# A change to a kernel

A Trainium2 kernel in Tile for eight cores. Each change is traced through the code before it is run; then its result is given, and at the end why.

## The inputs

From the reference program:

~~~python
kernel_name = 'mk_adaln_d1_jaxref_r8_0e0a1a'
~~~

The reference program's inputs, by name, type and shape, before any split over the cores:

~~~text
L0_attn_hidden_states: bfloat16 [32, 256, 128]
L0_attn_w_q: bfloat16 [32, 128]
L0_attn_w_k: bfloat16 [32, 128]
L0_attn_w_v: bfloat16 [32, 128]
L0_attn_w_o: bfloat16 [128, 32]
L0_attn_gate: bfloat16 [1]
L0_attn_memory: bfloat16 [32, 32]
L0_attn_memory_norm: bfloat16 [32]
L0_ffn_w_gate: bfloat16 [8, 128]
L0_ffn_W1: bfloat16 [8, 128, 512]
L0_ffn_b1: bfloat16 [8, 512]
L0_ffn_W2: bfloat16 [8, 512, 128]
L0_ffn_b2: bfloat16 [8, 128]
L0_c: bfloat16 [32, 128]
L0_wmod: bfloat16 [128, 768]
~~~

## The kernel

This version passes the check below. Lines that stand in the diff are not repeated here, as marked.

~~~python
# ... lines 1 to 5 stand in the diff
F32 = mybir.dt.float32
BF = mybir.dt.bfloat16
ALU = mybir.AluOpType
ACTF = mybir.ActivationFunctionType
AX = mybir.AxisListType
POOL = mybir.EngineType.Pool
SP = mybir.EngineType.SP
P = 128
LN_EPS = 1e-5
EPS = 1e-6
E = 8
def input_shard_spec():
    ax = ("core_a", "core_b", "hbm")
    return {"L0_attn_hidden_states": (ax, None, None), "L0_c": (ax, None)}
def route_to_root(arm):
    rank = arm.logical % 8
    base = arm.logical - rank
    phys = [logical_to_physical_core_id(base + r, arm.node_id_4) for r in range(8)]
    masks = [get_dma_mask_from_physical(p, phys[0]) for p in phys]
    root = PhysicalAddress.from_phys(phys[0], node_id=arm.node_id_4)
    return rank, root, masks[rank], sum(bin(m).count("1") for m in masks)
def kernel(tc, ins, outs):
    nc = tc.nc
    out = outs[0]
    x_d = ins["L0_attn_hidden_states"]
    with (
# ... lines 32 to 37 stand in the diff
        banks = [stack.enter_context(tc.psum_pool(name=f"bank{i}", bufs=1)) for i in range(8)]
        def ps(shape, dtype, name, bank):
            return banks[bank].tile(shape, dtype, name=name, tag="t")
        xv = x_d[:, :, :].rearrange("b (p j) d -> p b (j d)", j=2)
        x_sb = [cp.tile([P, 2, 256], BF, name=f"x_sb{ph}") for ph in range(2)]
        wst = cp.tile([96, P], BF, name="wst")
        wmod = cp.tile([P, 768], BF, name="wmod")
        c_sb = cp.tile([4, P], BF, name="c_sb")
        ident = cp.tile([P, P], BF, name="ident")
        mask = cp.tile([P, 2, 64], BF, name="mask")
        mem32 = cp.tile([32, 33], BF, name="mem32")
        wo4 = cp.tile([P, 4, 32], BF, name="wo4")
# ... lines 50 to 56 stand in the diff
            nc.sync.dma_start(out=x_sb[0][:, b], in_=xv[:, b])
        nc.scalar.dma_start(out=c_sb[:], in_=ins["L0_c"][:, :])
        nc.scalar.dma_start(out=wmod[:], in_=ins["L0_wmod"][:, :])
        nc.scalar.preload_act_table(ACTF.Exp)
        nc.scalar.dma_start(out=gate_bc[:], in_=ins["L0_attn_gate"][:].unsqueeze(0).to_broadcast([P, 1]))
        nc.sync.dma_start(out=wst[0:32], in_=ins["L0_attn_w_q"][:, :])
        nc.sync.dma_start(out=wst[32:64], in_=ins["L0_attn_w_k"][:, :])
        nc.sync.dma_start(out=wst[64:96], in_=ins["L0_attn_w_v"][:, :])
        nc.sync.dma_start(out=x_sb[1][:], in_=xv[:, 2:4])
# ... lines 66 to 75 stand in the diff
        nc.gpsimd.dma_start(out=mem32[:, 32:33], in_=ins["L0_attn_memory_norm"][:].unsqueeze(1))
        nc.gpsimd.dma_start(out=mem32[:, 0:32], in_=ins["L0_attn_memory"][:, :])
        nc.vector.memset(mask[:], 1.0)
        mhalf = cp.tile([P, 4], F32, name="mhalf")
        nc.vector.memset(mhalf[:], -0.5)
        bmask = cp.tile([P, 4, P], BF, name="bmask")
        nc.vector.memset(bmask[:], 0.0)
        for g in range(4):
            nc.vector.memset(bmask[32 * g:32 * g + 32, g, :], 1.0)
        ones32 = cp.tile([32, 32], BF, name="ones32")
        nc.vector.memset(ones32[:], 1.0)
        am = [cp.tile([P, 2, 4, 2, 64], BF, name=f"am{ph}") for ph in range(2)]
        v1 = [cp.tile([P, 2, 2, 33], BF, name=f"v1{ph}") for ph in range(2)]
        for ph in range(2):
            nc.vector.memset(v1[ph][:, :, :, 32:33], 1.0)
        wog = cp.tile([P, 4, 2, P], BF, name="wog")
        nc.vector.memset(wog[:], 0.0)
        def stats(mv, src, lo, hi):
            st = wp.tile([P, 4, 6], F32, name="st")
            for g in range(lo, hi):
                nc.vector.bn_stats(out=st[:, g], in_=src(g))
            for g in range(lo, hi):
                nc.vector.bn_aggr(out=mv[:, g], in_=st[:, g])
        def rsqrt(rs, mv, lo, hi):
            ve = wp.tile([P, 4], F32, name="ve")
            nc.vector.tensor_scalar_add(ve[:, lo:hi], mv[:, lo:hi, 1], LN_EPS)
            nc.gpsimd.tensor_tensor(out=rs[:, lo:hi], in0=ve[:, lo:hi], in1=mhalf[:, lo:hi], op=ALU.pow)
        def moments(name):
            return cp.tile([P, 4, 2], F32, name="mv" + name), cp.tile([P, 4], F32, name="rs" + name)
        def x_tile(ph):
            return lambda g: x_sb[ph][:, g // 2, (g % 2) * P:(g % 2 + 1) * P]
        def normalize(eng, dst, src, mv, rs, g):
            eng.tensor_scalar(out=dst[:, g], in0=src(g), scalar1=mv[:, g, 0:1], scalar2=rs[:, g:g + 1],
                              op0=ALU.subtract, op1=ALU.mult)
        def transposes(n, bb, name, bank):
            t_ps = ps([P, 2, P], BF, name, bank)
            for j in range(2):
                nc.tensor.transpose(t_ps[:, j], n[:, 2 * bb + j], ident[:])
            return t_ps
        def modulate(h, t_ps, ph, i, bb, act):
            b = 2 * ph + bb
            dst, src = h[:, bb], t_ps[:]
            if i == 0:
                dst = dst.rearrange("d a q -> d (a q)").rearrange("d (h j q) -> d j h q", h=2, j=2)
                src = src.rearrange("d j (h q) -> d j h q", h=2)
            if act:
                nc.scalar.activation(out=dst, in_=src, func=ACTF.Identity, scale=modT[:, i + 1, b:b + 1], bias=modT[:, i, b:b + 1])
            else:
# ... lines 124 to 134 stand in the diff
            mb = mask[:].unsqueeze(1).to_broadcast([P, 2, 2, 64])
            for k, (hk, hq) in enumerate(((0, 0), (1, 1))):
                nc.vector.tensor_tensor(out=am[ph][:, hk, :, hq].rearrange("p (b j) q -> p b j q", b=2),
                                        in0=a[2 * k][:].rearrange("p (b j) q -> p b j q", b=2), in1=mb, op=ALU.mult)
            if eng is nc.scalar:
                nc.scalar.copy(out=am[ph][:, 0, :, 1], in_=a[1][:])
            else:
                eng.tensor_copy(out=am[ph][:, 0, :, 1], in_=a[1][:])
        def readout(ph, pr, bank):
            mn = ps([P, 2, 4, 33], F32, "mn", bank)
            nc.tensor.matmul(mn[:, 0], lhsT=pr[0][:], rhs=memB[:], start=True, stop=True)
            for g in range(4):
                for hh in range(2):
                    nc.tensor.matmul(mn[:, 1, g], lhsT=am[ph][:, hh, g], rhs=v1[ph][:, hh, g // 2], start=hh == 0, stop=hh == 1)
            return mn
        def combine(mn):
            dn = wp.tile([P, 2, 4], F32, name="dn")
            nc.vector.tensor_scalar_max(dn[:], mn[:, :, :, 32], EPS)
            rd = wp.tile([P, 2, 4], F32, name="rd")
            nc.vector.reciprocal(rd[:], dn[:])
            cmb = wp.tile([P, 4, 2, 32], BF, name="cmb")
            nc.vector.tensor_tensor(out=cmb[:].rearrange("p g t e -> p t g e"), in0=mn[:, :, :, 0:32],
                                    in1=rd[:].unsqueeze(3).to_broadcast([P, 2, 4, 32]), op=ALU.mult)
            return cmb
        def residual_start(ph, bks):
            x2 = []
            for bb in range(2):
                x2_ps = ps([P, 2, P], F32, "x2", bks[bb])
                nc.tensor.matmul(x2_ps[:], lhsT=ident[:], rhs=x_sb[ph][:, bb], start=True, stop=False)
                x2.append(x2_ps)
            return x2
        def residual_T(cmb, bank):
            ct_ps = ps([P, 2, P], BF, "ct_ps", bank)
            for bb in range(2):
                nc.tensor.transpose(ct_ps[:, bb], cmb[:, 2 * bb:2 * bb + 2].rearrange("p j t e -> p (j t e)"), ident[:])
            return ct_ps
        def residual_copy(ct_ps):
            ct = wp.tile([P, 2, P], BF, name="ct")
            nc.vector.tensor_copy(out=ct[:], in_=ct_ps[:])
# ... lines 174 to 180 stand in the diff
                nc.tensor.matmul(lg_ps[:, g], lhsT=h2[:, g // 2, g % 2], rhs=wgT[:], start=True, stop=True)
            return lg_ps
        def router(lg_ps):
            lg = wp.tile([P, 4, E], F32, name="lg")
            nc.vector.tensor_copy(out=lg[:], in_=lg_ps[:])
            t8 = wp.tile([P, 4, 8], F32, name="t8")
            for g in range(4):
                nc.vector.max(out=t8[:, g], in_=lg[:, g])
            dl = wp.tile([P, 4, E], F32, name="dl")
            nc.vector.tensor_tensor(out=dl[:], in0=lg[:], in1=t8[:, :, 0:1].to_broadcast([P, 4, E]), op=ALU.subtract)
            cw = wp.tile([P, 4, E], F32, name="cw")
            nc.vector.tensor_tensor(out=cw[:], in0=lg[:], in1=t8[:, :, 1:2].to_broadcast([P, 4, E]), op=ALU.is_ge)
            yield
            th = wp.tile([P, 4, E], F32, name="th")
            nc.scalar.activation(out=th[:], in_=dl[:], func=ACTF.Tanh, scale=0.5)
            yield
            nc.vector.tensor_scalar(out=th[:], in0=th[:], scalar1=-0.5, scalar2=0.5, op0=ALU.mult, op1=ALU.add)
            er = wp.tile([P, 4, E], F32, name="er")
            nc.vector.reciprocal(er[:], th[:])
            nc.vector.tensor_scalar_add(er[:], er[:], -1.0)
            yield
            se = wp.tile([P, 4], F32, name="se")
            nc.vector.reduce_sum(out=se[:], in_=er[:], axis=AX.X)
            nc.vector.tensor_tensor(out=cw[:], in0=cw[:], in1=er[:], op=ALU.mult)
            ri = wp.tile([P, 4], F32, name="ri")
            nc.vector.reciprocal(ri[:], se[:])
            nc.vector.tensor_tensor(out=cw[:], in0=cw[:], in1=ri[:].unsqueeze(2).to_broadcast([P, 4, E]), op=ALU.mult)
            cwb = wp.tile([P, 4, E], BF, name="cwb")
# ... lines 209 to 238 stand in the diff
                                     start=True, stop=True, tile_position=(0, 32 * g))
                nc.tensor.matmul(kp[64 * bb:64 * bb + 64], lhsT=wT[:, 32:96], rhs=h[:, bb],
                                 start=True, stop=True, tile_position=(0, 64 * bb))
            for bb in range(2):
                for hh in range(2):
                    nc.tensor.matmul(vp[:, hh, bb], lhsT=h[:, bb, hh].rearrange("d j q -> d (j q)"), rhs=wT[:, 96:128],
                                     start=True, stop=True)
            yield
# ... lines 247 to 267 stand in the diff
        ns_ps = ps([32, 1], F32, "ns_ps", 1)
        nc.tensor.matmul(ns_ps[:], lhsT=ones32[:], rhs=mem32[:, 32:33], start=True, stop=True)
        mvA, rsA = moments("A")
        stats(mvA, x_tile(0), 0, 2)
        rsqrt(rsA, mvA, 0, 2)
        hc = cp.tile([P, 4], F32, name="hc")
        nc.vector.tensor_scalar_mul(hc[:], cT_ps[:], 0.5)
        th_c = cp.tile([P, 4], F32, name="th_c")
        nc.scalar.activation(out=th_c[:], in_=hc[:], func=ACTF.Tanh)
        stats(mvA, x_tile(0), 2, 4)
        rsqrt(rsA, mvA, 2, 4)
        silT = cp.tile([P, 4], BF, name="silT")
        nc.vector.scalar_tensor_tensor(out=silT[:], in0=th_c[:], scalar=1.0, in1=hc[:], op0=ALU.add, op1=ALU.mult)
        modT_ps = ps([P, 5, 4], F32, "modT_ps", 2)
        for i, j in enumerate((0, 1, 3, 4, 2)):
            nc.tensor.matmul(modT_ps[:, i], lhsT=wmod[:, j * P:(j + 1) * P], rhs=silT[:], start=True, stop=True)
        n1A = wp.tile([P, 4, P], BF, name="n1")
        for g in range(2):
            normalize(nc.vector, n1A, x_tile(0), mvA, rsA, g)
        tA0 = transposes(n1A, 0, "hT_ps", 3)
        modT = cp.tile([P, 4, 4], F32, name="modT")
        nc.vector.tensor_copy(out=modT[:, 0::2], in_=modT_ps[:, 0:4:2])
        nc.vector.tensor_scalar_add(modT[:, 1::2], modT_ps[:, 1:4:2], 1.0)
        hA = wp.tile([P, 2, 2, P], BF, name="hT")
        modulate(hA, tA0, 0, 0, 0, True)
        for g in range(2, 4):
            normalize(nc.vector, n1A, x_tile(0), mvA, rsA, g)
        wT_ps = ps([P, 96], BF, "wT_ps", 4)
        nc.tensor.transpose(wT_ps[:], wst[:], ident[0:96, 0:96])
        tA1 = transposes(n1A, 1, "hT_ps", 5)
        wT = cp.tile([P, P], BF, name="wT")
        nc.vector.tensor_copy(out=wT[:, 0:64], in_=wT_ps[:, 0:64])
        nc.vector.tensor_copy(out=wT[:, 64:128], in_=wT_ps[:, 32:96])
        modulate(hA, tA1, 0, 0, 1, False)
        tg = cp.tile([P, 1], F32, name="tg")
        nc.scalar.activation(out=tg[:], in_=gate_bc[:], func=ACTF.Tanh, scale=0.5)
        gaa = cp.tile([P, 4], F32, name="gaa")
        nc.scalar.activation(out=gaa[:], in_=modT_ps[:, 4], func=ACTF.Abs, scale=2.0)
        gas = cp.tile([P, 4], F32, name="gas")
        nc.vector.tensor_scalar(out=gas[:], in0=modT_ps[:, 4], scalar1=0.0, scalar2=-0.5, op0=ALU.is_ge, op1=ALU.add)
        rep32 = cp.tile([32, 4, 32], BF, name="rep32")
        nc.gpsimd.tensor_copy(out=rep32[:], in_=ident[0:32, 0:32].unsqueeze(1).to_broadcast([32, 4, 32]))
        gl = cp.tile([P, 1], F32, name="gl")
        nc.gpsimd.tensor_scalar(out=gl[:], in0=tg[:], scalar1=-0.5, scalar2=0.5, op0=ALU.mult, op1=ALU.add)
        sg = cp.tile([P, 1], F32, name="sg")
        nc.gpsimd.tensor_scalar(out=sg[:], in0=tg[:], scalar1=0.5, scalar2=0.5, op0=ALU.mult, op1=ALU.add)
        gaT = cp.tile([P, 4], F32, name="gaT")
        nc.vector.scalar_tensor_tensor(out=gaT[:], in0=gaa[:], scalar=0.5, in1=gas[:], op0=ALU.max, op1=ALU.mult)
        gm = cp.tile([32, 1], F32, name="gm")
        nc.vector.scalar_tensor_tensor(out=gm[:], in0=ns_ps[:], scalar=EPS, in1=sg[0:32], op0=ALU.is_ge, op1=ALU.mult)
        nc.gpsimd.tensor_scalar_mul(mem32[:, 0:32], mem32[:, 0:32], gm[:])
        nc.gpsimd.affine_select(out=mask[:], in_=mask[:], compare_op=ALU.is_ge, fill=0.0, base=63,
# ... lines 320 to 356 stand in the diff
            nc.tensor.transpose(wog_ps[:, b], woG[:, b], ident[:])
# ... lines 358 to 368 stand in the diff
        ct_ps = residual_T(cmbA, 2)
        ctA = residual_copy(ct_ps)
        residual(0, ctA, x2A)
        normalize(nc.gpsimd, n1B, x_tile(1), mvB, rsB, 3)
        for g in range(3):
            normalize(nc.vector, n1B, x_tile(1), mvB, rsB, g)
        for bb in range(2):
            modulate(hB, transposes(n1B, bb, "hT_ps", (0, 3)[bb]), 1, 0, bb, True)
        mv2A, rs2A = moments("2A")
# ... lines 378 to 384 stand in the diff
        n2A = wp.tile([P, 4, P], BF, name="n2")
        h2A = wp.tile([P, 2, 2, P], BF, name="h2T")
        for g in range(2):
            normalize(nc.vector, n2A, x2f(x2A), mv2A, rs2A, g)
        t20 = transposes(n2A, 0, "h2T_ps", 1)
        for g in range(2, 4):
            normalize(nc.vector, n2A, x2f(x2A), mv2A, rs2A, g)
        t21 = transposes(n2A, 1, "h2T_ps", 2)
# ... lines 393 to 403 stand in the diff
            def finish_projection():
                next(pB)
                st["pB"] = next(pB)
            def start_router(ph):
                v["r"] = router(v["lg"])
                next(v["r"])
            def end_router(ph):
                st["cw"][ph], v["cwb"] = next(v["r"])
# ... lines 412 to 417 stand in the diff
                g4n = cp.tile([4, P], F32, name="g4n")
                nc.vector.tensor_scalar(out=g4n[:], in0=g4_ps[:], scalar1=-0.25, scalar2=None, op0=ALU.min)
                g4s = cp.tile([4, P], F32, name="g4s")
                nc.vector.tensor_scalar(out=g4s[:], in0=g4_ps[:], scalar1=0.0, scalar2=None, op0=ALU.is_ge)
                g4p = cp.tile([4, P], F32, name="g4p")
                nc.vector.scalar_tensor_tensor(out=g4p[:], in0=g4_ps[:], scalar=0.25, in1=g4s[:], op0=ALU.max, op1=ALU.mult)
                nc.gpsimd.tensor_scalar(out=g4s[:], in0=g4s[:], scalar1=-1.0, scalar2=1.0, op0=ALU.mult, op1=ALU.add)
# ... lines 425 to 435 stand in the diff
            n2B = wp.tile([P, 4, P], BF, name="n2")
            h2B = wp.tile([P, 2, 2, P], BF, name="h2T")
            st["h2"][1] = h2B
            return [
                (0, finish_projection),
                (1, lambda: x2_copy(0, x2A)),
                (1, lambda: put("lg", lambda: logits(h2A, 6))),
                (2, lambda: start_router(0)),
                (3, lambda: next(v["r"])),
                (3, lambda: put("a", lambda: scores(st["pB"], (5, 7, 6)))),
                (4, lambda: next(v["r"])),
                (5, lambda: end_router(0)),
                (6, lambda: masked(1, v["a"], nc.vector)),
                (8, lambda: put("mn", lambda: readout(1, st["pB"], 5))),
                (9, lambda: put("cT", lambda: bias_T(v["cwb"], 7))),
                (10, lambda: put("cmb", lambda: combine(v["mn"]))),
# ... lines 452 to 466 stand in the diff
                (23, lambda: modulate(h2B, v["t1"], 1, 2, 1, False)),
                (25, lambda: put("lg", lambda: logits(h2B, 7))),
                (26, lambda: start_router(1)),
# ... lines 470 to 483 stand in the diff
        def prepare(eng, ph, bb):
            fo = wp.tile([P, 2, P], F32, name="fo")
            gs_ = slice(2 * bb, 2 * bb + 2)
            eng.tensor_tensor(out=fo[:], in0=acc[ph][:, gs_], in1=gb[:, 2 * ph + bb].unsqueeze(1).to_broadcast([P, 2, P]), op=ALU.mult)
# ... lines 488 to 505 stand in the diff
                              pid=root.pnc, routing_id=root.rid, dma_engine_mask=mask_)
                if rank == 0:
                    cc.wait_inc(cc.sems[b], arrivals, acquire=[every[:, b]])
                    nc.sync.dma_start(out=ov[b], in_=every[:, b])
        with tc.collective(replica_groups=[list(range(8))], shared_outs=[every[:]], sems=4) as cc:
            steps = [(ph, e, c, (0, 1)) for ph in range(2) for e in range(E) for c in range(4)][:-4]
            steps += [(1, E - 1, c, (bb,)) for bb in range(2) for c in range(4)]
            hps, gs, yps = {}, {}, {}
# ... lines 514 to 519 stand in the diff
                nc.tensor.matmul(hps[k][:, tiles(k)], lhsT=w1[:, e, c::4],
                                 rhs=st["h2"][ph][:].rearrange("d b j p -> d (b j) p")[:, tiles(k)], start=True, stop=True)
            def gelu(k):
                ph, e, c, bbs = steps[k]
                gs[k] = gp.tile([P, 4, P], BF, name="g")
                nc.scalar.activation(out=gs[k][:, tiles(k)], in_=hps.pop(k)[:, tiles(k)], func=ACTF.Gelu, bias=b1T[:, c, e:e + 1])
            def layer2(k):
                ph, e, c, bbs = steps[k]
                if c == 0:
                    yps[ph, e, bbs] = ps([P, 4, P], F32, "yp", 3 + (8 * ph + e + bbs[0]) % 2)
# ... lines 530 to 536 stand in the diff
                yp = yps[ph, e, (0, 1)]
                for g in gr:
# ... lines 539 to 566 stand in the diff
                    ship(cc, 1, 0, yps[1, E - 1, (0,)])
            layer2(n - 1)
            ship(cc, 1, 1, yps[1, E - 1, (1,)])
~~~

## The check

Each version is built for the chip and then run in the instruction-level simulator with its race detector on. The run must end, and the outputs must be finite and agree with the reference within bounds. A version can fail by a data race, a semaphore race, a deadlock, NaN or inf, wrong values, a read of memory that it has not written, or a refusal by the build. The simulator fills memory that was never written with NaN and refuses most reads of bytes that still belong to an earlier tile. Tile gives a tile its slot at its first write; tiles of one tag take their slots in the order in which the code first writes them, while other ready work may be reordered; a deadlock over slots is found when the kernel is built.

## Change 1, to the kernel above

~~~diff
--- before.py
+++ after.py
@@ -1,5 +1,6 @@
 from contextlib import ExitStack
 from concourse import bass, mybir
+from concourse.bass import MemoryType
 from concourse.libnrt import PhysicalAddress
 from concourse.masks import make_identity
 from concourse.replica_groups import get_dma_mask_from_physical, logical_to_physical_core_id
@@ -32,6 +33,7 @@
         tc.sbuf_pool(name="const", bufs=1) as cp,
         tc.sbuf_pool(name="work", bufs=2) as wp,
         tc.sbuf_pool(name="gel", bufs=8) as gp,
+        tc.tile_pool(name="dram", bufs=1, space=MemoryType.DRAM) as dp,
         ExitStack() as stack,
         tc.manual_schedule(),
     ):
@@ -50,7 +52,7 @@
         gate_bc = cp.tile([P, 1], BF, name="gate_bc")
         wg_sb = cp.tile([E, P], BF, name="wg_sb")
         b1_sb = cp.tile([E, 512], BF, name="b1_sb")
-        b2_sb = cp.tile([E, P], BF, name="b2_sb")
+        b2_sb = cp.tile([32, 4, P], BF, name="b2_sb")
         w1 = cp.tile([P, E, 512], BF, name="w1")
         w2 = cp.tile([P, E, 4, P], BF, name="w2")
         for b in range(2):
@@ -66,10 +68,12 @@
         nc.sync.dma_start(out=wo4[:], in_=ins["L0_attn_w_o"][:, :].unsqueeze(1).to_broadcast([P, 4, 32]))
         nc.sync.dma_start(out=wg_sb[:], in_=ins["L0_ffn_w_gate"][:, :])
         nc.sync.dma_start(out=b1_sb[:], in_=ins["L0_ffn_b1"][:, :])
-        nc.sync.dma_start(out=b2_sb[:], in_=ins["L0_ffn_b2"][:, :])
         for lo, hi in ((0, 1), (1, 2), (2, 4), (4, 8)):
             nc.sync.dma_start(out=w1[:, lo:hi], in_=ins["L0_ffn_W1"][lo:hi].rearrange("e d h -> d e h"))
             nc.sync.dma_start(out=w2[:, lo:hi], in_=ins["L0_ffn_W2"][lo:hi].rearrange("e (p c) d -> p e c d", c=4))
+        nc.gpsimd.memset(b2_sb[:], 0.0)
+        for g in range(4):
+            nc.sync.dma_start(out=b2_sb[E * g:E * g + E, g], in_=ins["L0_ffn_b2"][:, :])
         nc.vector.memset(ident[:], 1.0)
         nc.gpsimd.affine_select(out=ident[:], in_=ident[:], compare_op=ALU.is_equal, fill=0.0, base=0,
                                 pattern=[[-1, P]], channel_multiplier=1)
@@ -124,11 +128,14 @@
                 nc.vector.tensor_scalar(out=dst, in0=src, scalar1=modT[:, i + 1, b:b + 1], scalar2=modT[:, i, b:b + 1],
                                         op0=ALU.mult, op1=ALU.add)
         def scores(pr, bks):
-            qs, qB, ks = pr
+            qs, ks = pr
             a = []
             for bank, (hk, hq) in zip(bks, ((0, 0), (0, 1), (1, 1))):
                 t = ps([P, 4, 64], F32, "a", bank)
-                nc.tensor.matmul(t[:], lhsT=ks[:, hk], rhs=qB[:, :, 64 * hq:64 * hq + 64], start=True, stop=True)
+                for g in range(4):
+                    r = slice(32 * g, 32 * g + 32)
+                    nc.tensor.matmul(t[:, g], lhsT=ks[r, hk], rhs=qs[r, 64 * hq:64 * hq + 64], start=True, stop=True,
+                                     tile_position=(32 * g, 0))
                 a.append(t)
             return a
         def masked(ph, a, eng):
@@ -174,7 +181,7 @@
             return ct
         def residual(ph, ct, x2):
             for bb in range(2):
-                nc.tensor.matmul(x2[bb][:], lhsT=ct[:, bb], rhs=wog[:, 2 * ph + bb], start=False, stop=True)
+                nc.tensor.matmul(x2[bb][:], lhsT=ct[:, bb], rhs=wog[:, 2 * ph + bb], start=ph == 1, stop=True)
         def logits(h2, bank):
             lg_ps = ps([P, 4, E], F32, "lg_ps", bank)
             for g in range(4):
@@ -209,30 +216,27 @@
             nc.gpsimd.tensor_copy(out=cwb[:], in_=cw[:])
             yield cw, cwb
         def bias_T(cwb, bank):
-            cwT_ps = ps([E, 4, P], BF, "cwT_ps", bank)
-            for g in range(4):
-                nc.tensor.transpose(cwT_ps[:, g], cwb[:, g], ident[:])
+            cwT_ps = ps([32, P], BF, "cwT_ps", bank)
+            nc.tensor.transpose(cwT_ps[:], cwb[:].rearrange("p g e -> p (g e)"), ident[:])
             return cwT_ps
         def bias_copy(cwT_ps):
-            cwT = wp.tile([E, 4, P], BF, name="cwT")
+            cwT = wp.tile([32, P], BF, name="cwT")
             nc.vector.tensor_copy(out=cwT[:], in_=cwT_ps[:])
             return cwT
         def bias_mm(cwT, bank):
             bb_ps = ps([P, 4, P], F32, "bb_ps", bank)
-            for g in range(4):
-                nc.tensor.matmul(bb_ps[:, g], lhsT=cwT[:, g], rhs=b2_sb[:], start=True, stop=True)
+            nc.tensor.matmul(bb_ps[:], lhsT=cwT[:], rhs=b2_sb[:], start=True, stop=True)
             return bb_ps
         def bias_fold(bb_ps, ph, x2s):
             t = wp.tile([P, 2, 2, P], F32, name="gbb")
             gv = gb[:, 2 * ph:2 * ph + 2].unsqueeze(2).to_broadcast([P, 2, 2, P])
             nc.vector.tensor_tensor(out=t[:], in0=bb_ps[:].rearrange("p (b j) d -> p b j d", b=2), in1=gv, op=ALU.mult)
             nc.gpsimd.tensor_tensor(out=x2s[:], in0=x2s[:], in1=t[:], op=ALU.add)
-        def project(ph, hs, qbank, kbank):
+        def project(ph, hs, qbank, kbank, vbank):
             h = hs[:].rearrange("d b a q -> d b (a q)").rearrange("d b (h j q) -> d b h j q", h=2, j=2)
             qp = ps([P, P], F32, "qp", qbank)
-            kv = ps([P, 384], F32, "kv", kbank)
-            kp = kv[:, 0:256].rearrange("p (h s) -> p h s", h=2)
-            vp = kv[:, 256:384].rearrange("p (h b e) -> p h b e", h=2, b=2)
+            kp = ps([P, 2, P], F32, "kp", kbank)
+            vp = ps([P, 2, 2, 32], F32, "vp", vbank)
             for bb in range(2):
                 for g in (2 * bb, 2 * bb + 1):
                     nc.tensor.matmul(qp[32 * g:32 * g + 32], lhsT=wT[:, 0:32], rhs=h[:, g // 2, :, g % 2],
@@ -247,21 +251,22 @@
             qe = wp.tile([P, P], F32, name="qe")
             nc.vector.tensor_scalar_min(qe[:], qp[:], 0.0)
             ke = wp.tile([P, 2, P], F32, name="ke")
-            nc.scalar.activation(out=ke[:], in_=kp, func=ACTF.Relu, scale=-1.0)
+            nc.scalar.activation(out=ke[:], in_=kp[:], func=ACTF.Relu, scale=-1.0)
             nc.scalar.activation(out=qe[:], in_=qe[:], func=ACTF.Exp)
             nc.scalar.activation(out=ke[:], in_=ke[:], func=ACTF.Exp, scale=-1.0)
             yield
+            nc.vector.tensor_scalar_mul(v1[ph][:, :, :, 0:32], vp[:], gl[:])
+            yield
             qs = cp.tile([P, P], BF, name=f"qs{ph}")
             nc.vector.scalar_tensor_tensor(out=qs[:], in0=qp[:], scalar=0.0, in1=qe[:], op0=ALU.max, op1=ALU.add)
-            qB = cp.tile([P, 4, P], BF, name=f"qB{ph}")
-            qeng = nc.gpsimd if ph else nc.vector
-            qeng.tensor_tensor(out=qB[:], in0=qs[:].unsqueeze(1).to_broadcast([P, 4, P]), in1=bmask[:], op=ALU.mult)
             ks = cp.tile([P, 2, P], BF, name=f"ks{ph}")
             for hh in range(2):
                 nc.vector.scalar_tensor_tensor(out=ks[:, hh], in0=kp[:, hh], scalar=0.0, in1=ke[:, hh], op0=ALU.max, op1=ALU.add)
-            yield
-            nc.vector.tensor_scalar_mul(v1[ph][:, :, :, 0:32], vp, gl[:])
-            yield qs, qB, ks
+            yield qs, ks
+        def warm(n, bank, cols=256):
+            d = ps([P, cols], F32, "warm", bank)
+            for _ in range(n):
+                nc.tensor.matmul(d[:], lhsT=ident[:], rhs=bmask[:].rearrange("p g k -> p (g k)")[:, 0:cols], start=True, stop=True)
         x2f = lambda x2: (lambda g: x2[g // 2][:, g % 2])
         cT_ps = ps([P, 4], F32, "cT_ps", 0)
         nc.tensor.matmul(cT_ps[:], lhsT=c_sb[:], rhs=ident[0:4, 0:4], start=True, stop=True)
@@ -320,37 +325,34 @@
                                 pattern=[[1, 2], [1, 64]], channel_multiplier=-1)
         nc.gpsimd.affine_select(out=mask[0:64], in_=mask[0:64], compare_op=ALU.is_ge, fill=0.0, base=0,
                                 pattern=[[0, 2], [1, 64]], channel_multiplier=-1)
-        pA = project(0, hA, 6, 7)
+        pA = project(0, hA, 6, 7, 4)
         next(pA)
         woG = cp.tile([P, 4, P], BF, name="woG")
         mvB, rsB = moments("B")
         stB = wp.tile([P, 4, 6], F32, name="st")
         next(pA)
-        for g in range(3):
+        for g in range(2):
             nc.vector.bn_stats(out=stB[:, g], in_=x_tile(1)(g))
         mem_ps = ps([P, 33], F32, "mem_ps", 0)
         nc.tensor.matmul(mem_ps[:], lhsT=rep32[:].rearrange("p r k -> p (r k)"), rhs=mem32[:], start=True, stop=True)
-        b1_ps = ps([P, 4, E], BF, "b1_ps", 3)
+        b1_ps = ps([P, 5, E], BF, "b1_ps", 3)
         for c in range(4):
             nc.tensor.transpose(b1_ps[:, c], b1_sb[:, c::4], ident[0:E, 0:E])
-        wgT_ps = ps([P, E], BF, "wgT_ps", 4)
-        nc.tensor.transpose(wgT_ps[:], wg_sb[:], ident[0:E, 0:E])
+        nc.tensor.transpose(b1_ps[:, 4], wg_sb[:], ident[0:E, 0:E])
+        warm(5, 1)
         memB = cp.tile([P, 4, 33], BF, name="memB")
-        def fill_memory():
-            nc.vector.tensor_tensor(out=memB[:], in0=mem_ps[:].unsqueeze(1).to_broadcast([P, 4, 33]),
-                                    in1=bmask[:, :, 0:33], op=ALU.mult)
         nc.gpsimd.memset(am[0][:, 1, :, 0], 0.0)
         next(pA)
-        fill_memory()
+        nc.vector.tensor_tensor(out=memB[:], in0=mem_ps[:].unsqueeze(1).to_broadcast([P, 4, 33]), in1=bmask[:, :, 0:33], op=ALU.mult)
         projA = next(pA)
         for b in range(4):
             nc.scalar.activation(out=woG[:, b], in_=wo4[:].rearrange("p r e -> p (r e)"), func=ACTF.Identity, scale=gaT[:, b:b + 1])
         aA = scores(projA, (5, 2, 0))
         masked(0, aA, nc.scalar)
         b1T = cp.tile([P, 4, E], F32, name="b1T")
-        nc.scalar.copy(out=b1T[:], in_=b1_ps[:])
+        nc.scalar.copy(out=b1T[:], in_=b1_ps[:, 0:4])
         wgT = cp.tile([P, E], BF, name="wgT")
-        nc.scalar.copy(out=wgT[:], in_=wgT_ps[:])
+        nc.scalar.copy(out=wgT[:], in_=b1_ps[:, 4])
         wog_ps = ps([P, 4, P], BF, "wog_ps", 1)
         mnA = readout(0, projA, 6)
         for b in range(4):
@@ -358,11 +360,11 @@
         x2A = residual_start(0, (5, 7))
         nc.scalar.copy(out=wog[64:128, :, 1], in_=wog_ps[64:128])
         nc.scalar.copy(out=wog[0:64, :, 0], in_=wog_ps[0:64])
-        nc.vector.bn_stats(out=stB[:, 3], in_=x_tile(1)(3))
+        for g in range(2, 4):
+            nc.vector.bn_stats(out=stB[:, g], in_=x_tile(1)(g))
         for g in range(4):
             nc.vector.bn_aggr(out=mvB[:, g], in_=stB[:, g])
         rsqrt(rsB, mvB, 0, 4)
-        sel = cp.tile([4, 4, P], BF, name="sel")
         n1B = wp.tile([P, 4, P], BF, name="n1")
         cmbA = combine(mnA)
         hB = wp.tile([P, 2, 2, P], BF, name="hT")
@@ -378,7 +380,7 @@
         for lo in (0, 2):
             stats(mv2A, x2f(x2A), lo, lo + 2)
             rsqrt(rs2A, mv2A, lo, lo + 2)
-        pB = project(1, hB, 4, 6)
+        pB = project(1, hB, 4, 6, 3)
         next(pB)
         next(pB)
         nc.scalar.preload_act_table(ACTF.Gelu)
@@ -393,11 +395,11 @@
         modulate(h2A, t20, 0, 2, 0, False)
         modulate(h2A, t21, 0, 2, 1, False)
         nc.gpsimd.memset(am[1][:, 1, :, 0], 0.0)
-        nc.gpsimd.tensor_copy(out=sel[:], in_=ident[0:4, 0:4].unsqueeze(2).to_broadcast([4, 4, P]))
         every = cp.tile([P, 4, 8, 256], BF, name="every")
         x2s = [wp.tile([P, 2, 2, P], F32, name="x2s") for ph in range(2)]
         acc = [wp.tile([P, 4, P], F32, name="acc") for ph in range(2)]
-        gb = cp.tile([P, 4, P], F32, name="gb")
+        gb = cp.tile([P, 4, P], BF, name="gb")
+        w2g = cp.tile([P, 2, 2, 4, P], BF, name="w2g")
         st = {"h2": {0: h2A}, "cw": {}}
         def beside():
             v = {}
@@ -412,6 +414,10 @@
             def x2_copy(ph, x2):
                 for bb in range(2):
                     nc.vector.tensor_copy(out=x2s[ph][:, bb], in_=x2[bb][:])
+            def x2_add(bb):
+                nc.vector.tensor_tensor(out=x2s[1][:, bb].rearrange("p j d -> p (j d)"), in0=v["x2"][bb][:].rearrange("p j d -> p (j d)"),
+                                        in1=x_sb[1][:, bb], op=ALU.add)
+            x2b = lambda g: x2s[1][:, g // 2, g % 2]
             def gate_b():
                 g4_ps = ps([4, P], F32, "g4_ps", 6)
                 nc.tensor.matmul(g4_ps[:], lhsT=silT[:], rhs=wmod[:, 5 * P:6 * P], start=True, stop=True)
@@ -425,11 +431,13 @@
                 nc.gpsimd.tensor_tensor(out=g4n[:], in0=g4n[:], in1=g4s[:], op=ALU.mult)
                 v["g4"] = cp.tile([4, P], BF, name="g4")
                 nc.gpsimd.tensor_tensor(out=v["g4"][:], in0=g4p[:], in1=g4n[:], op=ALU.add)
-            def gate_b_mm():
-                gb_ps = ps([P, 4, P], F32, "gb_ps", 5)
-                for b in range(4):
-                    nc.tensor.matmul(gb_ps[:, b], lhsT=sel[:, b, :], rhs=v["g4"][:], start=True, stop=True)
-                nc.vector.tensor_copy(out=gb[:], in_=gb_ps[:])
+            def gate_b_spread():
+                g4_d = dp.tile([4, P], BF, name="g4_d")
+                nc.sync.dma_start(out=g4_d[:], in_=v["g4"][:])
+                nc.sync.dma_start(out=gb[:], in_=g4_d[:].unsqueeze(0).to_broadcast([P, 4, P]))
+            def scale_w2(e, b):
+                nc.gpsimd.tensor_tensor(out=w2g[:, e - E + 2, b - 2], in0=w2[:, e], in1=gb[:, b].unsqueeze(1).to_broadcast([P, 4, P]),
+                                        op=ALU.mult)
             def put(k, f):
                 v[k] = f()
             mv2B, rs2B = moments("2B")
@@ -452,15 +460,16 @@
                 (11, lambda: st.update(cwT0=bias_copy(v["cT"]))),
                 (12, lambda: put("ct_ps", lambda: residual_T(v["cmb"], 6))),
                 (13, lambda: put("ct", lambda: residual_copy(v["ct_ps"]))),
-                (14, lambda: put("x2", lambda: residual_start(1, (5, 7)))),
+                (14, lambda: put("x2", lambda: [ps([P, 2, P], F32, "x2", bank) for bank in (5, 7)])),
                 (14, lambda: residual(1, v["ct"], v["x2"])),
-                (15, lambda: stats(mv2B, x2f(v["x2"]), 0, 2)),
+                (15, lambda: x2_add(0)),
+                (15, lambda: stats(mv2B, x2b, 0, 2)),
                 (15, lambda: rsqrt(rs2B, mv2B, 0, 2)),
-                (16, lambda: stats(mv2B, x2f(v["x2"]), 2, 4)),
+                (16, lambda: x2_add(1)),
+                (16, lambda: stats(mv2B, x2b, 2, 4)),
                 (16, lambda: rsqrt(rs2B, mv2B, 2, 4)),
-                (18, lambda: [normalize(nc.vector, n2B, x2f(v["x2"]), mv2B, rs2B, g) for g in range(0, 2)]),
-                (19, lambda: [normalize(nc.vector, n2B, x2f(v["x2"]), mv2B, rs2B, g) for g in range(2, 4)]),
-                (19, lambda: x2_copy(1, v["x2"])),
+                (18, lambda: [normalize(nc.vector, n2B, x2b, mv2B, rs2B, g) for g in range(0, 2)]),
+                (19, lambda: [normalize(nc.vector, n2B, x2b, mv2B, rs2B, g) for g in range(2, 4)]),
                 (20, lambda: put("t0", lambda: transposes(n2B, 0, "h2T_ps", 6))),
                 (21, lambda: modulate(h2B, v["t0"], 1, 2, 0, False)),
                 (22, lambda: put("t1", lambda: transposes(n2B, 1, "h2T_ps", 5))),
@@ -470,14 +479,15 @@
                 (28, lambda: next(v["r"])),
                 (29, lambda: next(v["r"])),
                 (30, lambda: end_router(1)),
-                (31, gate_b),
-                (38, gate_b_mm),
-                (39, lambda: put("bb", lambda: bias_mm(st["cwT0"], 7))),
-                (41, lambda: bias_fold(v["bb"], 0, x2s[0])),
-                (42, lambda: put("cT", lambda: bias_T(v["cwb"], 6))),
-                (44, lambda: put("cwT", lambda: bias_copy(v["cT"]))),
-                (46, lambda: put("bb", lambda: bias_mm(v["cwT"], 5))),
-                (48, lambda: bias_fold(v["bb"], 1, x2s[1])),
+                (32, gate_b),
+                (36, gate_b_spread),
+                (38, lambda: put("bb", lambda: bias_mm(st["cwT0"], 7))),
+                (40, lambda: put("cT", lambda: bias_T(v["cwb"], 6))),
+                (42, lambda: put("cwT", lambda: bias_copy(v["cT"]))),
+                (44, lambda: bias_fold(v["bb"], 0, x2s[0])),
+                (45, lambda: put("bb", lambda: bias_mm(v["cwT"], 5))),
+                (47, lambda: bias_fold(v["bb"], 1, x2s[1])),
+                (48, lambda: [scale_w2(e, b) for e in (E - 2, E - 1) for b in (2, 3)]),
             ]
         ov = out[:, :, :].rearrange("(r b) (p j) d -> b p r (j d)", b=4, j=2)
         pre = {1: wp.tile([P, 4, P], F32, name="pre")}
@@ -488,18 +498,17 @@
             eng.tensor_tensor(out=pre[ph][:, gs_], in0=fo[:], in1=x2s[ph][:, bb], op=ALU.add)
         def ship(cc, ph, bb, yp):
             b = 2 * ph + bb
-            t = wp.tile([P, 2, P], F32, name="t")
-            rows, rest = (2 * bb, 2 * bb + 2), pre.get(ph)
+            ob = cp.tile([P, 2, P], BF, name=f"ob{b}")
             if yp is None:
-                nc.vector.tensor_tensor(out=t[:], in0=acc[ph][:, rows[0]:rows[1]], in1=gb[:, b].unsqueeze(1).to_broadcast([P, 2, P]),
+                t = wp.tile([P, 2, P], F32, name="t")
+                nc.vector.tensor_tensor(out=t[:], in0=acc[ph][:, 2 * bb:2 * bb + 2], in1=gb[:, b].unsqueeze(1).to_broadcast([P, 2, P]),
                                         op=ALU.mult)
-                rest = x2s[ph][:].rearrange("p b j d -> p (b j) d")
-            for j in range(2 if yp is not None else 0):
-                g = 2 * bb + j
-                nc.vector.scalar_tensor_tensor(out=t[:, j], in0=yp[:, g], scalar=st["cw"][ph][:, g, E - 1:E], in1=gb[:, b],
-                                               op0=ALU.mult, op1=ALU.mult)
-            ob = cp.tile([P, 2, P], BF, name=f"ob{b}")
-            nc.vector.tensor_tensor(out=ob[:], in0=t[:], in1=rest[:, rows[0]:rows[1]], op=ALU.add)
+                nc.vector.tensor_tensor(out=ob[:], in0=t[:], in1=x2s[ph][:, bb], op=ALU.add)
+            else:
+                for j in range(2):
+                    g = 2 * bb + j
+                    nc.vector.scalar_tensor_tensor(out=ob[:, j], in0=yp[:, g], scalar=st["cw"][ph][:, g, E - 1:E], in1=pre[ph][:, g],
+                                                   op0=ALU.mult, op1=ALU.add)
             for arm in tc.SwitchCoreId([POOL, SP], n=256):
                 rank, root, mask_, arrivals = route_to_root(arm)
                 cc.remote_dma(every[:, b, rank], ob[:].rearrange("p j d -> p (j d)"), remote_sem=cc.sems[b],
@@ -514,6 +523,12 @@
             def tiles(k):
                 bbs = steps[k][3]
                 return slice(2 * bbs[0], 2 * bbs[-1] + 2)
+            def layer1_first():
+                for bb in range(2):
+                    for k in range(3):
+                        if bb == 0:
+                            hps[k] = ps([P, 4, P], F32, "hp", k % 3)
+                        nc.tensor.matmul(hps[k][:, 2 * bb:2 * bb + 2], lhsT=w1[:, 0, k::4], rhs=h2A[:, bb], start=True, stop=True)
             def layer1(k):
                 ph, e, c, bbs = steps[k]
                 hps[k] = ps([P, 4, P], F32, "hp", k % 3)
@@ -530,7 +545,8 @@
                 yp = yps[ph, e, bbs]
                 ts = range(2 * bbs[0], 2 * bbs[-1] + 2)
                 for g in ts:
-                    nc.tensor.matmul(yp[:, g], lhsT=gs[k][:, g], rhs=w2[:, e, c], start=c == 0 and g == ts[0],
+                    w = w2g[:, e - E + 2, g // 2, c] if ph and e >= E - 2 else w2[:, e, c]
+                    nc.tensor.matmul(yp[:, g], lhsT=gs[k][:, g], rhs=w, start=c == 0 and g == ts[0],
                                      stop=c == 3 and g == ts[-1])
                 del gs[k]
             def accumulate(ph, e, gr):
@@ -539,28 +555,31 @@
                     cw = st["cw"][ph][:, g, e:e + 1]
                     if e == 0:
                         nc.vector.tensor_scalar_mul(acc[ph][:, g], yp[:, g], cw)
+                    elif (ph, e) == (1, E - 2):
+                        nc.vector.scalar_tensor_tensor(out=pre[1][:, g], in0=yp[:, g], scalar=cw, in1=pre[1][:, g],
+                                                       op0=ALU.mult, op1=ALU.add)
                     else:
                         nc.vector.scalar_tensor_tensor(out=acc[ph][:, g], in0=yp[:, g], scalar=cw, in1=acc[ph][:, g],
                                                        op0=ALU.mult, op1=ALU.add)
             side = beside()
             n = len(steps)
-            layer1(0)
-            layer1(1)
+            layer1_first()
             for k in range(n):
                 gelu(k)
                 if k >= 1:
                     layer2(k - 1)
-                if k + 2 < n:
+                if 1 <= k < n - 2:
                     layer1(k + 2)
                 while side and side[0][0] <= k:
                     side.pop(0)[1]()
                 ph, e, r = (k - 5) // 32, (k - 5) % 32 // 4, (k - 5) % 4
                 if k >= 5 and r < 2 and (ph, e) < (1, E - 2):
                     accumulate(ph, e, (2 * r, 2 * r + 1))
-                if k == 60:
-                    accumulate(1, E - 2, (0, 1, 2, 3))
+                if k == 59:
                     prepare(nc.vector, 1, 0)
                     prepare(nc.gpsimd, 1, 1)
+                if k == 61:
+                    accumulate(1, E - 2, (0, 1, 2, 3))
                 if k in (51, 55):
                     ship(cc, 0, (k - 51) // 4, None)
                 if k == n - 4:
~~~

### Trace

1. Hunks, in order.
 - Import of `MemoryType`; new DRAM pool `dp`, bufs 1.
 - `b2_sb` goes from [8,128] to [32,4,128] BF: gpsimd memset, then four sync DMAs into partitions 8g..8g+8, column block g.
 - `scores`: one matmul over 128 rows with `qB` becomes four 32-row matmuls with `tile_position=(32 * g, 0)`, into `t[:, g]` of the same tile `t`.
 - `residual`: `start=ph == 1`.
 - `bias_T`, `bias_copy`, `bias_mm`: [32,128] transpose and one matmul.
 - `project`: `kv` split into `kp` and `vp` with a `vbank`; `v1` written earlier; `qB` gone. New `warm`.
 - Phase A: vbank 4, two bn_stats moved, `wgT` shares `b1_ps` (bank 3), `warm(5, 1)`, `sel` gone.
 - Phase B: vbank 3; `gb` BF; `w2g` [P,2,2,4,128] BF.
 - `beside`: `x2_add`, `x2b`, `gate_b_spread`, `scale_w2`, new step numbers.
 - `ship`, `layer1_first`, `layer2` with `w2g`, `accumulate` into `pre[1]`, `prepare` at 59.

2. `b2_sb`. The memset covers all 32 partitions before the four DMAs are traced; Tile orders the overlapping writes. For g=3 the DMA writes rows 24..31, block 3. The matmul gives `bb_ps[p,g,d]` = sum over rows 8g'+e of `cwT` times `b2_sb`; only g'=g is nonzero. The transpose of `cwb` flattened `(g e)` puts e of tile g in row 8g+e, which matches. Output is 4*128 = 512 fp32, exactly one bank. This closes.

3. `scores`, values. `wT[:, 0:64]` holds q,k and `wT[:, 64:128]` holds k,v, so `wT[:, 32:96]` is k twice. `kp[64*bb:64*bb+64]` therefore holds k of batch bb in two 32-row copies, and `ks[r, hk]` for r = 32g..32g+32 is k of batch g//2. `qp[32*g:...]` is q of tile g. The product equals what the masked `qB` gave. Shapes: lhsT [32,128], rhs [32,64], out [128,64], legal.

4. `scores`, memory. Does anything keep the four writes into `t` apart? For one pair (hk,hq), `t = ps([P, 4, 64], F32, "a", bank)` is 1024 bytes per partition, inside one 2 KiB bank. Trips:
 - g=0: rows 0..31 of the array, row tile 0, output columns 0..63, partitions 0..127.
 - g=1: row tile 32, columns 64..127 of the same bank, same four quadrants.
 - g=3: row tile 96, columns 192..255, same bank.
 The four follow each other on the tensor queue with nothing between. The Trainium skill's tensor engine page says matmuls at distinct row groups run concurrently, starting about 4 ns apart, while 64 columns take far longer to stream. Its PSUM page says different row tiles may not access one bank at once, that software must order them, and that it measured a collision error at 4 or more fp32 columns per matmul. Disjoint columns do not help, since the rule is per bank and quadrant.
 Does Tile add an order? For two tensor-engine instructions it gives queue order only, and this is documented as not enough across row tiles. In-order issue and completion of matmuls do not separate their writes in time. No semaphore, dependency or separate bank appears in the loop. The removed code used one full-height matmul per bank and had no such pair. The printed column-tiled `qp` and `kp` writes use row position 0 and different quadrants, so they are a different case. This is a PSUM bank conflict, first at `aA = scores(projA, (5, 2, 0))`, again in phase B with banks 5, 7, 6.

5. `project`. The order is now matmuls, exps, `v1`, then qs and ks; still four yields. Phase A calls next four times; phase B two, then `finish_projection` two. `gl` is traced before the third next of phase A. Bank 4 in A: `wT_ps` is already copied to `wT`. Bank 3 in B: the `hT_ps` tile is read by `modulate` before; `vp` is read at k=0, ahead of `layer2(0)` at k=1, which takes `yp` bank 3. Closes.

6. `warm(5, 1)`: reads `ident` and `bmask`, both written; bank 1's `ns_ps` was read by `gm` earlier, and `wog_ps` comes later. Five start=True writes with one stationary operand over all rows raise no row-tile question. `b1_ps[:, 4]` is a transpose of [8,128] into [128,8], an even count of 2-byte elements, clear of blocks 0..3.

7. `residual`. For ph=0 `residual_start` writes with start=True and the residual adds. For ph=1 the first write is start=True and `x2_add` adds `x_sb[1]` on VectorE, one PSUM input and one SBUF input, giving `x2s[1]`, which stats and normalize read. Same sum; closes.

8. Gate. `gate_b` at 32 writes `v["g4"]`; at 36 it goes to `g4_d` in DRAM and back as a broadcast to `gb`. Tile sees write then read of `g4_d`, so the second DMA waits. First reader of `gb`: `bias_fold` at 44. Bank 7 is taken by `bb` at 38 and read at 44; `v["bb"]` is replaced only at 45, in bank 5.

9. `w2g` is written at 48, index e-E+2 in 0..1 and b-2 in 0..1. The first read is step 56 (ph 1, e 6), in `layer2(56)` at k=57. `scale_w2` multiplies along d, the output axis, so the gate is folded in. At k=57 and 58 `acc` takes e=5; at 59 `prepare` forms `pre`; at 60 `layer2(59)` ends e=6; at 61 `pre` takes it. n = 60+8 = 68. `yp` for (1,7,(1,)) uses bank 3 from `layer2(64)` at k=65, after the read at 61. `ship` then adds `yp*cw` to `pre`, with no second gate. Closes.

10. `layer1_first` fills hp banks 0, 1, 2 in two column halves over all 128 rows; each half is a complete matmul, so clearing bits loses no data. `layer1(3)` at k=1 reuses bank 0 after `gelu(0)`. Closes.

11. Weighing. The arithmetic, slots and ordering of the new gate path hold. The only fault found is step 4: four concurrent row tiles write one bank and nothing orders them, on every schedule. It is also earlier in time than the new gate path. The remaining doubt is whether the simulator models that conflict between two tensor-engine writes. The forecast is a PSUM bank conflict reported as a race.

Verdict before the run: it fails with a data race (chance of passing: 25 in 100).

### Result

The version failed with a data race.

~~~text
concourse.bass_interp.WorkerRaceCondition: Worker process crashed during simulation: 1 (exit code 1), 2 (exit code 1), 3 (exit code 1), 4 (exit code 1), 5 (exit code 1), 6 (exit code 1), 7 (exit code 1), 8 (exit code 1)
Worker 1 raised bass_rust.PsumBankConflict: PSUM bank conflict (core 0): PE WRITE(a_322) and the earlier PE WRITE(a_322) both use PSUM bank 5, partitions 0-31, and nothing orders them: the earlier instruction is PE instruction #68 and engine PE is only synchronized with PE instructions through #46. PSUM collision: two Tensor Engine matmuls from different row tiles (stationary operands at SBUF partitions 0 and 32, tiling mode 32x128) write the same PSUM bank quadrant (partitions 0-127 and 0-127) without ordering. The PE array runs different row tiles of one tiling mode concurrently; on trn2 thi [cut]
Prior Instruction I-323 :  PE Matmult out=[dt.float32@a_322_set:[[256, 128], [1, 64]]] in=[dt.bfloat16@qs0_313_set:[[128, 32], [1, 64]], dt.bfloat16@ks0_315_set:[[256, 32], [1, 128]]] start_tensor_calc=True stop_tensor_calc=True tile_size=(32, 128) tile_position=(0, 0) ldweights=False  layer=timed_kernel
Current Instruction I-324 :  PE Matmult out=[dt.float32@a_322_set+64:[[256, 128], [1, 64]]] in=[dt.bfloat16@qs0_313_set+4096:[[128, 32], [1, 64]], dt.bfloat16@ks0_315_set+8192:[[256, 32], [1, 128]]] start_tensor_calc=True stop_tensor_calc=True tile_size=(32, 128) tile_position=(32, 0) ldweights=False  layer=timed_kernel
Prior Instruction Traceback:
File "kernel.py", line 350, in kernel
aA = scores(projA, (5, 2, 0))
File "kernel.py", line 137, in scores
nc.tensor.matmul(t[:, g], lhsT=ks[r, hk], rhs=qs[r, 64 * hq:64 * hq + 64], start=True, stop=True,
~~~

## Trying a fix

Step 4 of the trace found this. The message names PE writes I-323 and I-324: `a_322`, bank 5, row tiles 0 and 32, `scores(projA, (5, 2, 0))`; its text is cut. The fix gives each row tile of `scores` its own bank, also in phase B.

~~~diff
--- before.py
+++ after.py
@@ -130,22 +130,19 @@
         def scores(pr, bks):
             qs, ks = pr
-            a = []
-            for bank, (hk, hq) in zip(bks, ((0, 0), (0, 1), (1, 1))):
-                t = ps([P, 4, 64], F32, "a", bank)
+            a = [ps([P, 3, 64], F32, "a", bank) for bank in bks]
+            for k, (hk, hq) in enumerate(((0, 0), (0, 1), (1, 1))):
                 for g in range(4):
                     r = slice(32 * g, 32 * g + 32)
-                    nc.tensor.matmul(t[:, g], lhsT=ks[r, hk], rhs=qs[r, 64 * hq:64 * hq + 64], start=True, stop=True,
+                    nc.tensor.matmul(a[g][:, k], lhsT=ks[r, hk], rhs=qs[r, 64 * hq:64 * hq + 64], start=True, stop=True,
                                      tile_position=(32 * g, 0))
-                a.append(t)
             return a
         def masked(ph, a, eng):
-            mb = mask[:].unsqueeze(1).to_broadcast([P, 2, 2, 64])
-            for k, (hk, hq) in enumerate(((0, 0), (1, 1))):
-                nc.vector.tensor_tensor(out=am[ph][:, hk, :, hq].rearrange("p (b j) q -> p b j q", b=2),
-                                        in0=a[2 * k][:].rearrange("p (b j) q -> p b j q", b=2), in1=mb, op=ALU.mult)
-            if eng is nc.scalar:
-                nc.scalar.copy(out=am[ph][:, 0, :, 1], in_=a[1][:])
-            else:
-                eng.tensor_copy(out=am[ph][:, 0, :, 1], in_=a[1][:])
+            for g in range(4):
+                for k in range(2):
+                    nc.vector.tensor_tensor(out=am[ph][:, k, g, k], in0=a[g][:, 2 * k], in1=mask[:, g % 2], op=ALU.mult)
+                if eng is nc.scalar:
+                    nc.scalar.copy(out=am[ph][:, 0, g, 1], in_=a[g][:, 1])
+                else:
+                    eng.tensor_copy(out=am[ph][:, 0, g, 1], in_=a[g][:, 1])
         def readout(ph, pr, bank):
             mn = ps([P, 2, 4, 33], F32, "mn", bank)
@@ -348,5 +345,5 @@
         for b in range(4):
             nc.scalar.activation(out=woG[:, b], in_=wo4[:].rearrange("p r e -> p (r e)"), func=ACTF.Identity, scale=gaT[:, b:b + 1])
-        aA = scores(projA, (5, 2, 0))
+        aA = scores(projA, (5, 2, 0, 4))
         masked(0, aA, nc.scalar)
         b1T = cp.tile([P, 4, E], F32, name="b1T")
@@ -451,8 +448,8 @@
                 (2, lambda: start_router(0)),
                 (3, lambda: next(v["r"])),
-                (3, lambda: put("a", lambda: scores(st["pB"], (5, 7, 6)))),
+                (3, lambda: put("a", lambda: scores(st["pB"], (5, 7, 6, 4)))),
                 (4, lambda: next(v["r"])),
+                (4, lambda: masked(1, v["a"], nc.vector)),
                 (5, lambda: end_router(0)),
-                (6, lambda: masked(1, v["a"], nc.vector)),
                 (8, lambda: put("mn", lambda: readout(1, st["pB"], 5))),
                 (9, lambda: put("cT", lambda: bias_T(v["cwb"], 7))),
~~~

Each `a[g]` holds three 64-column blocks, 768 bytes, from one row tile. Bank 4 is free in phase A after `v1` reads `vp`, and in phase B after `qs` reads `qp`; `masked` at 4 precedes `yp` in bank 4 at k=5. ScalarE and VectorE now read the same score tiles, which Tile serializes. The main risk is a second fault that the first one hid, in the new gate path or `ship`. Chance of passing: 77 in 100.

The patched version passed the check.

The pass confirms the cause and that the four-way product gives right values; the patched version was not run on a chip. It cures the fault: within each call of `scores` each row tile has a bank of its own, and the split stays. It gives up a fourth bank, bank 4, three wide reads per phase for twelve narrow ones, and `masked` at 6 for 4. The forecast's "now read the same score tiles" holds only in phase A; phase B passes `nc.vector`.

## Why change 1 failed

The rule is in the Trainium skill's PSUM page: different row tiles may not write one bank quadrant at once, disjoint columns included. Queue order on the tensor engine does not separate such writes. Before the change, one full-height matmul per bank against `qB` left no second row tile. The hazard is real on the chip: the page reports a measured collision error at four or more columns per matmul, and each of these has 64.

The trace in hindsight. Step 4 decided it, with the right call, pair, bank and cause. Its doubt in step 11, "whether the simulator models that conflict between two tensor-engine writes", is settled: it does. Recounted: step 2's 512 fp32 fill one bank; step 9's 60+8 = 68 steps holds, as does its first `w2g` read at step 56. Step 7 holds against the code. One count in step 1 is off: it says "two bn_stats moved", but only the one for g=2 moves, since the one for g=3 already stood at the later place; nothing turned on it. The code of steps 5 to 10 is kept by the patched version, which passed, except that `masked` for phase B now stands at 4. Step 3's claim that the four-way product equals the masked one is borne out by the same run.

To carry over. When matmuls of one tiling mode sit in different row tiles, as the start partitions of the stationary operands `ks[r, hk]` put them here, check that no two of them write one PSUM bank quadrant with nothing but queue order between them. Giving each row tile its own bank is the simple way; disjoint columns of one bank do not separate them.
